# A change to a kernel

A Trainium2 kernel in raw Bass. Each change is traced through the code before it is run; then its result is given, and at the end why.

## The inputs

From the reference program:

~~~python
kernel_name = 'mk_xattn_ffn_d1_seqx_r8_5c8827'
~~~

The reference program's inputs, by name, type and shape:

~~~text
x: float32 [1, 1024, 128]
ctx_1024: float32 [1, 6404, 128]
L0_xattn_w_cq: float32 [128]
L0_xattn_b_cq: float32 []
L0_xattn_w_c: float32 [128]
L0_xattn_b_c: float32 []
L0_xattn_w_q: float32 [128]
L0_xattn_b_q: float32 []
L0_xattn_W_l: float32 [128, 512]
L0_xattn_b_l: float32 [128]
L0_ffn_wr: float32 [128, 8]
L0_ffn_br: float32 [8]
L0_ffn_w1: float32 [8, 128, 512]
L0_ffn_b1: float32 [8, 512]
L0_ffn_w2: float32 [8, 512, 128]
L0_ffn_b2: float32 [8, 128]
~~~

## The kernel

This version passes the check below. Parts that the changes do not touch are left out, as marked.

~~~python
import concourse.bass as bass
from concourse import mybir
from contextlib import ExitStack
import math
F32 = mybir.dt.float32
F16 = mybir.dt.float16
I32 = mybir.dt.int32
ACT = mybir.ActivationFunctionType
ALU = mybir.AluOpType
AX = mybir.AxisListType
P = 128
def build(nc, x, ctxT, w3, b3, wlT, b_l, wr, br, w1, b1, w2, b2, out):
    N, D = x.shape
    Q = ctxT.shape[1]
    E, _, F = w1.shape
    T = N // P
    QT = -(-Q // P)
    QP = QT * P
    FC = F // P
    CH = 512
    NCH = -(-Q // CH)
    GR = 2 * CH
    NG = -(-Q // GR)
    TW = GR // P
    TAILP = QP - (NG - 1) * GR
    QE = Q - (NG - 1) * GR
    GS = 16.0
    LIFT = 14 * math.log(2.0)
# ... lines 29 to 39 stand in the diff
    RING = 3
    FILLS = -(-NB // RING)
    BATCHES = ((0, 3), (3, 7), (7, 11), (11, NB))
    XRE = E * F + (F + D) + (F + D) // 2
    AHEAD = 5
    SLOTS = 8
    PARTS = 4
    BANKS = 3
# ... lines 48 to 53 left out
    with es:
        def sb(name, shape, dt=F32):
            return es.enter_context(nc.sbuf_tensor(name, shape, dt))
        def sem(name):
            return es.enter_context(nc.semaphore(name))
        tri = sb("tri", [P, E, E])
# ... lines 60 to 62 left out
        wp = sb("wp", [P, 4, E * F], F16)
# ... lines 64 to 67 left out
        S = sb("S", [P, SLOTS, GR])
# ... lines 69 to 78 left out
        ones = sb("ones", [P, P])
# ... lines 80 to 82 left out
        before = sb("before", [P, P], F16)
        ones16 = sb("ones16", [P, P], F16)
        stageT = sb("stageT", [P, Q])
# ... lines 86 to 103 left out
        eb = sb("eb", [P, T])
        es1 = sb("es1", [P, 1])
        warm = sb("warm", [P, 3])
        Bi = sb("Bi", [P, 1])
        q2c = sb("q2c", [P, 1])
# ... lines 109 to 122 stand in the diff
        qT_flat = qT[:, :, :, :].rearrange("p n a w -> p (n a w)")
        aT, caT = qT_flat[:, 0:2 * N].bitcast(F32), qT_flat[:, 2 * N:4 * N].bitcast(F32)
        pay = qT_flat[:, 4 * N:4 * N + 2 * T * ROW].bitcast(F32).rearrange("p (t w) -> p t w", w=ROW)
        at = [0]
        late = S[:, 3:SLOTS, :].rearrange("p s w -> p (s w)")
        def carve(n, dt=F32):
            at[0] += n
# ... lines 130 to 146 stand in the diff
        x2n = pay[:, :, 0:D]
# ... lines 148 to 158 stand in the diff
        psS = [es.enter_context(nc.psum_tensor(f"psS{i}", [P, GR], F32)) for i in range(BANKS)]
        psX = es.enter_context(nc.psum_tensor("psX", [P, CH], F32))
        psO = es.enter_context(nc.psum_tensor("psO", [P, CH], F32))
        psA = [psO, psX]
        x_landed = sem("x_landed")
# ... lines 164 to 211 left out
        x2n_ready = sem("x2n_ready")
# ... lines 213 to 216 left out
        chosen_ready = sem("chosen_ready")
        ranks_in_psum = sem("ranks_in_psum")
        dve_chain = sem("dve_chain")
        route_consts = sem("route_consts")
# ... lines 221 to 226 left out
        tokens_ready = sem("tokens_ready")
        experts_ready = sem("experts_ready")
        pos_ready = sem("pos_ready")
        rows_sent = sem("rows_sent")
        rows_landed = [sem(f"rows_landed{g}") for g in range(len(BATCHES))]
        rest_landed = [sem(f"rest_landed{g}") for g in range(len(BATCHES))]
        block_w_landed = [sem(f"block_w_landed{k}") for k in range(WSLOTS)]
        chosen_rows = sem("chosen_rows")
        xT_in_psum = sem("xT_in_psum")
        xT_high = sem("xT_high")
        xT_low = sem("xT_low")
        h_in_psum = sem("h_in_psum")
        h_high = sem("h_high")
        h_full = sem("h_full")
        h_low = sem("h_low")
        y_in_psum = sem("y_in_psum")
        y_part = sem("y_part")
        y_ready = sem("y_ready")
# ... lines 245 to 261 stand in the diff
        aT_psum = [psS[2][:, 0:CH], psS[2][:, CH:GR], psS[2][:, CH:GR], psO[:, 0:P]]
        z_psum = [psS[0][:, 0:CH], psS[1][:, 0:CH], psO[:, P:P + D]]
        x2T_psum = [psS[2][:, 0:CH], psS[2][:, CH:GR]]
# ... lines 265 to 270 stand in the diff
        def columns(n):
            w = cols(n, GR)[1] - n * GR
            buf = qT[:, n, :, :] if n < NG - 1 else qTend[:, :, :]
            return buf[:, 0, 0:w], buf[:, 1, 0:w]
        def rows_of(n):
            k = len(tiles(n))
# ... lines 277 to 296 left out
        def block_w(b):
            k = b % WSLOTS
            return spare[k // (WSLOTS // 2)][:, k % (WSLOTS // 2) * 4 * F:(k % (WSLOTS // 2) + 1) * 4 * F]\
                .rearrange("p (a f) -> p a f", f=F)
        @block.sync
        def _(sp):
            sp.dma_start(x_sb[:, :, :], x.rearrange("(t p) d -> p t d", p=P)).then_inc(x_landed, 16)
            for n in range(NG):
                a, b = cols(n, GR)
                sp.dma_start(stageT[:, a:b], ctxT[:, a:b]).then_inc(qT_landed[n], 16)
            sp.dma_start(blr[:, :], b_l.rearrange("(o d) -> o d", o=1).broadcast_to([P, D])).then_inc(late_landed, 16)
            sp.dma_start(brs[:, :], br.rearrange("(o d) -> o d", o=1).broadcast_to([P, E])).then_inc(late_landed, 16)
            sp.dma_start(wrs[:, :], wr).then_inc(late_landed, 16)
            sp.dma_start(wl[:, :, :], wlT.rearrange("(k p) o -> p k o", p=P)).then_inc(late_landed, 16)
            for n in (0, 2, 1, 3, 5, 4, 6):
                sp.wait_ge(qTh_ready, n + 1)
                if n in DVE_LOW:
                    sp.wait_ge(qTl_ready, DVE_LOW.index(n) + 1)
                else:
                    sp.wait_ge(qTl_pool_ready, POOL_LOW.index(n) + 1)
                src, dst = rows_of(n)
                sp.dma_start_transpose(dst, src).then_inc(qn_landed[n], 16)
            def transpose(t, e):
                wait_low(sp, t, e)
                if t > 0:
                    sp.wait_ge(pv_done, (t - 1) * NG + e + 1)
                src, _, _, dst = piece(t, e)
                sp.dma_start_transpose(dst, src).then_inc(pT_landed[e], 16)
# ... lines 325 to 328 left out
            def load_w2(k):
                n = E // H
                sp.dma_start(stageT[:, k * WC:(k + 1) * WC].rearrange("p (e k d) -> p e k d", k=FC, d=D),
                             w2[k * n:(k + 1) * n].rearrange("e (k p) d -> p e k d", p=P)).then_inc(w_landed[H + k], 16)
# ... lines 333 to 335 left out
            for r in (0, 32):
                sp.dma_start(b12f[r:r + E, 0:F], b1).then_inc(b12_landed, 16)
                sp.dma_start(b12f[r:r + E, F:F + D], b2).then_inc(b12_landed, 16)
            for e in range(1, NG):
                transpose(0, e)
            sp.dma_start(x_re, x.rearrange("(t p) d -> p t d", p=P)).then_inc(x_re_landed, 16)
# ... lines 342 to 350 left out
            sp.wait_ge(empty_ready, 2)
            for k in range(FILLS):
                k0, k1 = k * RING, min((k + 1) * RING, NB)
                sp.dma_start(xs[k0 * P:k1 * P, :].rearrange("(k p) w -> p k w", p=P),
                             empty[:, :].unsqueeze(1).broadcast_to([P, k1 - k0, ROW])).then_inc(slots_emptied, 16)
            expert_reg = [sp.alloc_register(f"expert{j}") for j in range(NB)]
            sp.wait_ge(w_low, T)
            sp.wait_ge(experts_ready, 1)
            sp.reg_load(expert_reg[0:FIRST], bexp[0:1, 0:FIRST])
# ... lines 360 to 366 stand in the diff
                sp.dma_start(rows[:, s0:s1, a:b],
# ... lines 368 to 397 stand in the diff
            nc.gpsimd.memset(ones[:, :], 1.0).then_inc(consts_ready, 1)
            pool.wait_ge(consts_ready, 2)
            nc.gpsimd.affine_select(out=idf[:, :], in_=idf[:, :], compare_op=ALU.not_equal, fill=1.0, base=0,
                                    pattern=[[-1, P]], channel_multiplier=1).then_inc(consts_ready, 1)
            nc.gpsimd.memset(qTend[:, :, :], 0.0).then_inc(consts_ready, 1)
            nc.gpsimd.memset(Ptail[:, :, :], 0.0).then_inc(consts_ready, 1)
            for n in POOL_LOW:
                pool.wait_ge(qTh_ready, n + 1)
                hi, lo = columns(n)
                for a in range(0, GR, CHUNK):
                    r = slice(a, a + CHUNK)
                    last = nc.gpsimd.tensor_tensor(lo[:, r], stageT[:, n * GR + a:n * GR + a + CHUNK], hi[:, r],
                                                   ALU.subtract)
# ... lines 411 to 414 left out
            def then(ins):
                step[0] += 1
                ins.then_inc(route_consts, 1)
                pool.wait_ge(route_consts, step[0])
            def numbers(dst, n, pattern, base=0):
# ... lines 420 to 426 stand in the diff
                                         pattern=[[1, E], [-1, E]], channel_multiplier=0))
            then(nc.gpsimd.memset(ones16[:, :], 1.0))
            then(nc.gpsimd.affine_select(out=before[:, :], in_=ones16[:, :], compare_op=ALU.is_gt, fill=0.0, base=0,
                                         pattern=[[1, P]], channel_multiplier=-1))
            then(nc.gpsimd.iota(token[:, :], pattern=[[P, T]], base=0, channel_multiplier=1))
            then(nc.gpsimd.tensor_copy(row_no[:, :], token[:, 0:1]))
            then(nc.gpsimd.tensor_scalar(row_no[32:64, :], row_no[32:64, :], -32.0, None, ALU.add))
            def low_piece(t, e):
                pool.wait_ge(high_done, t * NG + e + 1)
                _, hi, lo, _ = piece(t, e)
# ... lines 437 to 442 left out
            nc.gpsimd.tensor_scalar(g32[:, CH:N], cT[:, CH:N], vecs16[:, 0:1], vecs16[:, 1:2], ALU.mult,
                                    ALU.add).then_inc(late_g_ready, 1)
            pool.wait_ge(late_g_ready, 1)
            nc.gpsimd.tensor_copy(gh[:, CH:N], g32[:, CH:N]).then_inc(late_gh_ready, 1)
            pool.wait_ge(late_gh_ready, 1)
            nc.gpsimd.tensor_tensor(gl[:, CH:N], g32[:, CH:N], gh[:, CH:N], ALU.subtract).then_inc(late_gl_ready, 1)
            low_piece(0, 3)
            pool.wait_ge(b12_landed, 64)
            then(nc.gpsimd.memset(b12[:, :], 0.0))
            then(nc.gpsimd.tensor_copy(b12[0:E, :], b12f[0:E, :]))
            then(nc.gpsimd.tensor_copy(b12t[32:32 + E, :], b12f[32:32 + E, :]))
            nc.gpsimd.tensor_tensor(b12[32:32 + E, :], b12f[32:32 + E, :], b12t[32:32 + E, :],
                                    ALU.subtract).then_inc(b12_ready, 1)
            pool.wait_ge(b12_ready, 1)
            nc.gpsimd.memset(empty[:, :], 0.0).then_inc(empty_ready, 1)
# ... lines 458 to 467 stand in the diff
                pool.wait_ge(w_landed[n], 16)
                if n == H:
                    pool.wait_ge(w_low, H)
                for a in range(0, WC, CHUNK):
                    last = nc.gpsimd.tensor_copy(parts[:, 0, at + a:at + a + CHUNK], src[:, a:a + CHUNK])
                last.then_inc(w_high, 1)
                pool.wait_ge(w_high, n + 1)
                for a in range(0, WC, CHUNK):
                    last = nc.gpsimd.tensor_tensor(parts[:, 1, at + a:at + a + CHUNK], src[:, a:a + CHUNK],
                                                   parts[:, 0, at + a:at + a + CHUNK], ALU.subtract)
# ... lines 478 to 481 left out
            nc.gpsimd.tensor_tensor(x_re, x_re, blr[:, :].unsqueeze(1).broadcast_to([P, T, D]),
                                    ALU.add).then_inc(x_re_ready, 1)
# ... lines 484 to 486 left out
                low_piece(t, 3)
                for n in splits[t]:
                    split(n)
            for e in (1, 3, 5):
# ... lines 491 to 506 stand in the diff
                                        oob_is_err=False).then_inc(y_landed, 16)
            pool.wait_ge(y_landed, 16 * NB)
        @block.scalar
        def _(act):
# ... lines 511 to 516 left out
            nc.scalar.activation(warm[:, 0:1], ones[:, 0:1], ACT.Sqrt)
            deviation(1, 0, H)
            for n in range(NG):
# ... lines 520 to 523 left out
                nc.scalar.copy(columns(n)[0], stageT[:, a:b]).then_inc(qTh_ready, 1)
            act.wait_ge(cT_in_psum, 1)
            act.wait_ge(g_ready, 2)
            nc.scalar.copy(cT[:, 0:CH], cT_psum[0][:, :]).then_inc(cT_ready, 1)
# ... lines 528 to 533 left out
            nc.scalar.copy(cT[:, CH:N], cT_psum[1][:, :]).then_inc(cT_ready, 1)
# ... lines 535 to 539 left out
            def high(t, e):
# ... lines 541 to 548 left out
                _, hi, _, _ = piece(t, e)
                nc.scalar.copy(hi, slot(t, e)).then_inc(high_done, 1)
# ... lines 551 to 562 left out
            for t in range(H, TA):
                nc.scalar.activation(x2n[:, t, :], x1[:, t, :], ACT.Identity, bias=sc1[:, t:t + 1],
                                     scale=rstd[:, t:t + 1]).then_inc(x2n_act_ready, 1)
            for g, (a, b) in enumerate(((0, H), (H, TA))):
                act.wait_ge(x2T_in_psum, g + 1)
                nc.scalar.copy(x2T[:, a * P:b * P], x2T_psum[g][:, 0:(b - a) * P]).then_inc(x2T_ready, 1)
# ... lines 569 to 576 stand in the diff
                act.wait_ge(xT_in_psum, g + 1)
                nc.scalar.copy(xTp[:, 0, s0:s1, :], psXT[g % 2][:, 0:(s1 - s0) * P].rearrange("p (b w) -> p b w", w=P))\
                    .then_inc(xT_high, 1)
            def hidden(b):
                i = b % RING
                act.wait_ge(h_in_psum, b + 1)
                if b >= RING:
                    act.wait_ge(y_in_psum, b - RING + 1)
# ... lines 585 to 591 stand in the diff
                hidden(b)
        @block.vector
        def _(dve):
            chain = [0]
            def link(ins):
                chain[0] += 1
                ins.then_inc(dve_chain, 1)
                dve.wait_ge(dve_chain, chain[0])
# ... lines 600 to 607 left out
            def variance(t0, t1):
                r = slice(t0, t1)
                nc.vector.tensor_scalar(sc2[:, r], mv[:, r, 1], EPS, None, ALU.add).then_inc(var_ready, 1)
# ... lines 611 to 619 left out
            def normalise(src, dst, t0, t1, done):
                variance(t0, t1)
                deviation(t0, t1)
                for t in range(t0, t1):
                    nc.vector.tensor_scalar(dst[:, t, :], src[:, t, :], mv[:, t, 0:1], rstd[:, t:t + 1],
                                            ALU.subtract, ALU.mult).then_inc(done, 1)
# ... lines 626 to 629 left out
            nc.vector.tensor_scalar(vecs16[:, :], vecs[:, 0:2], GS, None, ALU.mult).then_inc(vecs16_ready, 1)
            dve.wait_ge(vecs16_ready, 1)
            nc.vector.tensor_copy(b3r[:, :], b3s[:, :].broadcast_to([3, T])).then_inc(g_ready, 1)
# ... lines 633 to 636 left out
            nc.vector.tensor_tensor(gl[:, 0:CH], g32[:, 0:CH], gh[:, 0:CH], ALU.subtract).then_inc(g_ready, 1)
            def low_qT(n):
# ... lines 639 to 641 left out
                nc.vector.tensor_tensor(lo, stageT[:, a:b], hi, ALU.subtract).then_inc(qTl_ready, 1)
            def scores(u, n):
                dve.wait_ge(scores_in_psum, u * NG + n + 1)
                past = u * (NG - 1) + n - SLOTS
                if past == -1:
                    dve.wait_ge(c_late_ready, T - H)
# ... lines 648 to 657 left out
            def row_max(u):
                dve.wait_ge(scores_out, (u + 1) * NG)
                nc.vector.tensor_reduce(out=mx[:, u:u + 1], in_=mxp[:, :], axis=AX.X, op=ALU.max).then_inc(max_parts, 1)
                dve.wait_ge(max_parts, u + 1)
                nc.vector.tensor_scalar(negb[:, u:u + 1], mx[:, u:u + 1], -1.0, LIFT,
                                        ALU.mult, ALU.add).then_inc(negb_ready, 1)
            def low(t, e):
# ... lines 665 to 667 left out
                _, hi, lo, _ = piece(t, e)
                nc.vector.tensor_tensor(lo, slot(t, e), hi, ALU.subtract).then_inc(low_done, 1)
            def attended(t):
                acc = psA[t % 2]
                nc.vector.tensor_reduce(out=Ls[:, :], in_=Lp[:, t * NG:(t + 1) * NG], axis=AX.X,
                                        op=ALU.add).then_inc(o_small, 1)
# ... lines 674 to 677 left out
                nc.vector.tensor_scalar(otmp[:, :], acc[:, 0:D], Li[:, :], None, ALU.mult).then_inc(o_small, 1)
                dve.wait_ge(o_small, 3 * t + 3)
                nc.vector.scalar_tensor_tensor(out=a_sb[:, t * D:(t + 1) * D], in0=acc[:, D:2 * D],
                                               scalar=Li[:, :], in1=otmp[:, :], op0=ALU.mult,
                                               op1=ALU.add).then_inc(o_out, 1)
# ... lines 683 to 690 left out
            nc.vector.scalar_tensor_tensor(out=sc1[:, H:T], in0=mv[:, H:T, 0], scalar=-1.0, in1=rstd[:, H:T],
                                           op0=ALU.mult, op1=ALU.mult).then_inc(shift_ready, 1)
# ... lines 693 to 698 left out
            for u in range(1, T):
# ... lines 700 to 708 left out
                if u == 1:
                    dve.wait_ge(row_term_in_psum, 1)
                    nc.vector.tensor_copy(row_term[:, :], psX[:, 0:T]).then_inc(row_term_ready, 1)
            low(T - 2, NG - 1)
            def transposed(g):
# ... lines 714 to 718 left out
                nc.vector.tensor_tensor(caT[:, a:b], aT[:, a:b], cT[:, a:b], ALU.mult).then_inc(caT_ready, 1)
# ... lines 720 to 730 left out
            nc.vector.tensor_reduce(out=m1[:, :], in_=Mrow[:, :], axis=AX.X, op=ALU.max).then_inc(m1_ready, 1)
# ... lines 732 to 734 left out
            nc.vector.tensor_reduce(out=m2[:, :], in_=psS[1][0:1, 0:P], axis=AX.X, op=ALU.max).then_inc(m2_ready, 1)
            transposed(0)
            dve.wait_ge(top_in_psum, 1)
            nc.vector.tensor_scalar(nM[:, :], psS[0][:, CH:CH + 1], -1.0, None, ALU.mult).then_inc(nM_ready, 1)
# ... lines 739 to 745 left out
            nc.vector.scalar_tensor_tensor(out=wc2[:, :], in0=wl[:, 3, :], scalar=q2c[:, :], in1=wl[:, 0, :],
                                           op0=ALU.mult, op1=ALU.add).then_inc(wc2_ready, 1)
# ... lines 748 to 756 left out
            nc.vector.scalar_tensor_tensor(out=sc1[:, H:TA], in0=mv[:, H:TA, 0], scalar=-1.0, in1=rstd[:, H:TA],
                                           op0=ALU.mult, op1=ALU.mult).then_inc(shift_ready, 1)
            for t in range(H):
                nc.vector.tensor_scalar(x2n[:, t, :], x1[:, t, :], mv[:, t, 0:1], rstd[:, t:t + 1],
                                        ALU.subtract, ALU.mult).then_inc(x2n_ready, 1)
            attended(T - 1)
            transposed(3)
            iob = iota_e[:, :].unsqueeze(1)
            def best(logits, t0, t1):
                n, r = t1 - t0, slice(t0, t1)
                io = iob.broadcast_to([P, n, E])
                logit = logits.rearrange("p (t e) -> p t e", e=E)
                link(nc.vector.tensor_reduce(out=rmx[:, r], in_=logit, axis=AX.X, op=ALU.max))
                link(nc.vector.tensor_tensor(cand[:, r, :], logit,
                                             rmx[:, r].unsqueeze(2).broadcast_to([P, n, E]), ALU.is_lt))
                link(nc.vector.scalar_tensor_tensor(out=cand[:, r, :], in0=cand[:, r, :], scalar=float(E), in1=io,
                                                    op0=ALU.mult, op1=ALU.add))
                link(nc.vector.tensor_reduce(out=rmx[:, r], in_=cand[:, r, :], axis=AX.X, op=ALU.min))
                return io, rmx[:, r].unsqueeze(2).broadcast_to([P, n, E])
# ... lines 776 to 786 stand in the diff
                                         nblk[:, :].unsqueeze(1).broadcast_to([P, E, E]), ALU.mult))
# ... lines 788 to 808 stand in the diff
                nc.vector.tensor_tensor(xTp[:, 1, s0:s1, :],
                                        psXT[g % 2][:, 0:(s1 - s0) * P].rearrange("p (b w) -> p b w", w=P),
                                        xTp[:, 0, s0:s1, :], ALU.subtract).then_inc(xT_low, 1)
            def hidden_low(b):
                i = b % RING
                dve.wait_ge(h_full, b + 1)
                nc.vector.tensor_tensor(hp[:, i, 1, :], hf[:, i, :], hp[:, i, 0, :], ALU.subtract).then_inc(h_low, 1)
# ... lines 816 to 841 stand in the diff
                if b >= 1:
                    finish_half(b - 1)
# ... lines 844 to 855 stand in the diff
            def turn_c(h):
                for t in range(h * H, (h + 1) * H):
                    if h == 0:
                        pe.wait_ge(c_ready, t + 1)
                    else:
                        pe.wait_ge(c_late_ready, t - H + 1)
                    last = nc.tensor.transpose(cT_psum[h][:, (t - h * H) * P:(t - h * H + 1) * P], c_sb[:, t, :],
# ... lines 863 to 865 left out
            def scores(u, c):
# ... lines 867 to 870 left out
                dst = bank(u, n)[:, (c % 2) * CH:(c % 2) * CH + b - a]
# ... lines 872 to 904 left out
            for c in range(NCH):
                if c % 2 == 0 and c // 2 in DVE_LOW:
                    pe.wait_ge(qTl_ready, DVE_LOW.index(c // 2) + 1)
                elif c % 2 == 0:
                    pe.wait_ge(qTl_pool_ready, POOL_LOW.index(c // 2) + 1)
# ... lines 910 to 933 left out
            def linear_a(g):
# ... lines 935 to 939 left out
                for t in range(t0, t1):
                    k = t // H if t < T - 1 else 2
                    dst = z_psum[k][:, (t - GROUPS[k][0]) * D:(t - GROUPS[k][0] + 1) * D]
                    r = slice(t * P, (t + 1) * P)
                    nc.tensor.matmul(dst, aT[:, r], wl[:, 1, :], start=(t == GROUPS[k][0]), stop=False,
                                     skip_group_check=True)
# ... lines 946 to 953 left out
            def turn_x2():
                for g, (t0, t1) in enumerate(((0, H), (H, TA))):
                    if g == 0:
                        pe.wait_ge(x2n_ready, H)
                    else:
                        pe.wait_ge(x2n_act_ready, TA - H)
# ... lines 960 to 963 left out
            def router():
                pe.wait_ge(late_landed, 16 * NLATE)
                nc.tensor.matmul(router_psum.rearrange("p (t e) -> p t e", e=E), ones[0:1, :],
                                 brs[0:1, :].unsqueeze(1).broadcast_to([1, TA, E]), start=True, stop=False,
                                 skip_group_check=True)
# ... lines 969 to 985 left out
            nc.tensor.transpose(psS[1][0:1, 0:P], m1[:, :], idf[:, :]).then_inc(m1T_in_psum, 1)
# ... lines 987 to 1004 left out
                weighted(T - 1, e)
            turn_x2()
            turn_a(3)
            router()
# ... lines 1009 to 1015 stand in the diff
                                 oneh[:, t, :].unsqueeze(1).broadcast_to([P, TA - 1 - t, E]),
                                 start=False, stop=(t == TA - 2), skip_group_check=True)
# ... lines 1018 to 1061 stand in the diff
            def down(b):
                i = b % RING
                if b >= RING:
                    pe.wait_ge(y_ready, b - RING + 1)
                pe.wait_ge(h_high, b + 1)
                for f in range(FC):
                    nc.tensor.matmul(psY[i].rearrange("p (a d) -> p a d", a=2), hp[:, i, 0, f * P:(f + 1) * P],
                                     weights(b)[:, 2:4, f * P:(f + 1) * P],
                                     start=(f == 0), stop=False, skip_group_check=True)
                nc.tensor.matmul(psY[i][:, 0:D], bias_rows(b), b12[:, F:F + D], start=False, stop=False, skip_group_check=True)
                pe.wait_ge(h_low, b + 1)
                for f in range(FC):
                    last = nc.tensor.matmul(psY[i][:, 0:D], hp[:, i, 1, f * P:(f + 1) * P],
                                            weights(b)[:, 2, f * P:(f + 1) * P],
                                            start=False, stop=(f == FC - 1), skip_group_check=True)
                last.then_inc(y_in_psum, 1)
# ... lines 1078 to 1096 stand in the diff
    import concourse.bacc as _bacc
    from concourse import mybir as _mybir
    from concourse.bass_utils import run_bass_kernel_spmd as _run
    a = {k: _np.asarray(v) for k, v in inputs.items()}
    arrays = {
        "in_x": a["x"][0],
        "in_ctxT": a["ctx_1024"][0].T,
        "in_w3": _np.stack([a["L0_xattn_w_cq"], a["L0_xattn_w_q"], a["L0_xattn_w_c"]], axis=1),
# ... lines 1105 to 1122 left out
~~~

## The check

Each version is built for the chip and then run in the instruction-level simulator with its race detector on. The run must end, and the outputs must be finite and agree with the reference within bounds. A version can fail by a data race, a semaphore race, a deadlock, NaN or inf, wrong values, a read of memory that it has not written, or a refusal by the build. The simulator fills memory that was never written with NaN and refuses most reads of bytes that still belong to an earlier tile.

## Change 1, to the kernel above

~~~diff
--- before.py
+++ after.py
@@ -29,11 +29,10 @@
     EPS = 1e-5
     WC = E * F // (T // 2)
     TA = T - 1
-    NB = TA + E - 1
-    NBLK = E + NB
-    ROUTE_CONSTS = 19
+    NB = T + E - 1
+    ROUTE_CONSTS = 16
     WSLOTS = 12
-    FIRST = 2
+    FIRST = 4
     NSMALL, NLATE = 2, 4
     ROW = 2 * D + 1
     NOWHERE = 1 << 20
@@ -109,14 +108,13 @@
         wrs = sb("wrs", [P, E])
         brs = sb("brs", [P, E])
         iota_e = sb("iota_e", [P, E])
-        kedge = sb("kedge", [P, E, TA])
+        kedge = sb("kedge", [P, E, T])
         slot_no = sb("slot_no", [P, NB, E])
         row_no = sb("row_no", [P, 1])
         token = sb("token", [P, T], I32)
         wc2 = gh[:, 0:2 * D].bitcast(F32)
         x_re = stageT[:, XRE:XRE + N].rearrange("p (t d) -> p t d", d=D)
         b12 = stageT[:, XRE + N:XRE + N + (F + D) // 2].bitcast(F16)
-        pick = stageT[:, E * F:E * F + E * P // 2].bitcast(F16).rearrange("p (e w) -> p e w", w=P)
         empty = stageT[:, E * F + E * P // 2:E * F + E * P // 2 + ROW]
         ints = stageT[:, XRE - NB * E:XRE].bitcast(I32)
         w1raw = w2p[:, :, :].rearrange("p a n -> p (a n)").bitcast(F32)
@@ -130,17 +128,19 @@
             got = late[:, at[0] - n:at[0]]
             return got.bitcast(dt) if dt != F32 else got
         rows = carve(NB * ROW).rearrange("p (b w) -> p b w", w=ROW)
-        more = carve(E * TA).rearrange("p (a b) -> p a b", b=TA)
+        more = carve(E * T).rearrange("p (a b) -> p a b", b=T)
         below = carve(E * E).rearrange("p (a b) -> p a b", b=E)
         rank = carve(TA * E).rearrange("p (a b) -> p a b", b=E)
         cand = carve(T * E).rearrange("p (a b) -> p a b", b=E)
-        mask = carve(E)
-        chosen = carve(NB // 2, F16)
+        chosen = carve((NB + 1) // 2, F16)
         past = carve(NB * E).rearrange("p (a b) -> p a b", b=E)
-        oneh = carve(TA * E // 2, F16).rearrange("p (a b) -> p a b", b=E)
+        hit = carve(NB * E).rearrange("p (a b) -> p a b", b=E)
+        oneh = carve(T * E // 2, F16).rearrange("p (a b) -> p a b", b=E)
         nblk, sblk, eblk = carve(E), carve(E), carve(E)
-        posf, rmx, bexpf = carve(TA), carve(T), carve(NB)
-        pos, bexp = carve(TA, I32), carve(NB, I32)
+        nall, extra, ahead, shift = carve(E), carve(E), carve(E), carve(E)
+        place, over, opened, worth = carve(E), carve(E), carve(E), carve(E)
+        posf, rmx, bexpf, fix = carve(T), carve(T), carve(NB), carve(NB)
+        pos, bexp, bexp_all = carve(T, I32), carve(NB, I32), carve(NB, I32)
         parts_ring = Phl[:, :, :, :].rearrange("p r a w -> p (r a w)")
         spare = [PT[:, :, :].rearrange("p j c -> p (j c)"), qn[:, :, :].rearrange("p j d -> p (j d)")]
         hp = parts_ring[:, 0:RING * 2 * F].rearrange("p (r a f) -> p r a f", r=RING, a=2)
@@ -148,11 +148,10 @@
         x1 = pay[:, :, D:2 * D]
         x2T = S[:, 0, :]
         hf = parts_ring[:, RING * 2 * F:RING * 4 * F].bitcast(F32).rearrange("p (r f) -> p r f", f=F)
-        xTp = S[:, 1:3, :].rearrange("p r w -> p (r w)")[:, 0:(NB + 1) * P].bitcast(F16)\
+        xTp = S[:, 1:3, :].rearrange("p r w -> p (r w)")[:, 0:NB * P].bitcast(F16)\
             .rearrange("p (a b w) -> p a b w", a=2, w=P)
         yf = stageT[:, 0:NB * D].rearrange("p (b d) -> p b d", d=D)
         yt = stageT[:, NB * D:(NB + RING) * D].rearrange("p (r d) -> p r d", d=D)
-        y7 = stageT[:, (NB + RING) * D:(NB + RING + E) * D].rearrange("p (e d) -> p e d", d=D)
         x_sb = S[:, SLOTS - 1, :].rearrange("p (t d) -> p t d", d=D)
         b12f = stageT[0:40, E * F:E * F + F + D]
         b12t = stageT[0:40, E * F + F + D:E * F + F + D + (F + D) // 2].bitcast(F16)
@@ -245,17 +244,16 @@
         y_landed = sem("y_landed")
         x7T_in_psum = sem("x7T_in_psum")
         x7T_ready = sem("x7T_ready")
-        x7T_high = sem("x7T_high")
-        x7T_low = sem("x7T_low")
         router7_in_psum = sem("router7_in_psum")
-        mask_ready = sem("mask_ready")
-        out7_landed = sem("out7_landed")
+        chosen7_ready = sem("chosen7_ready")
+        ranks7_in_psum = sem("ranks7_in_psum")
+        pos7_ready = sem("pos7_ready")
         xs = nc.dram_tensor("rows_by_expert", [NB * P, ROW], F32).ap()
         block = es.enter_context(nc.Block())
         psH = [psS[i][:, 0:CH] for i in range(RING)]
         psY = [psS[i][:, CH:CH + 2 * D] for i in range(RING)]
         psXT = [psX, psO]
-        X_TURN = [E - 1, E + 1] + [E + s0 - 3 for s0, _ in BATCHES[2:]]
+        X_TURN = [0, 1] + [s0 - 3 for s0, _ in BATCHES[2:]]
         H = T // 2
         GROUPS = ((0, H), (H, T - 1), (T - 1, T))
         TURNS = ((0, H), (H, T - 2), (T - 2, T - 1), (T - 1, T))
@@ -265,6 +263,7 @@
         cT_psum = [psO, psX]
         router_psum = psS[0][:, CH:CH + TA * E]
         rank_psum, count_psum = psS[0][:, 0:TA * E], psS[1][:, 0:E]
+        rank7_psum, count7_psum = psS[1][:, 2 * E:3 * E], psS[1][:, 4 * E:5 * E]
         x7T_psum, router7_psum = psO[:, 2 * P:3 * P], psX[:, 0:E]
         POOL_LOW = (0, 2, 3, 5)
         DVE_LOW = [n for n in range(NG) if n not in POOL_LOW]
@@ -360,7 +359,7 @@
             ex = [sp.snap(r, min_val=0, max_val=E - 1) for r in expert_reg[0:FIRST]]
             def fetch(b):
                 if b >= WSLOTS:
-                    sp.wait_ge(y_in_psum, E + b - WSLOTS + 1)
+                    sp.wait_ge(y_in_psum, b - WSLOTS + 1)
                 sp.dma_start(block_w(b), wp[:, :, bass.ds(ex[b] * F, F)]).then_inc(block_w_landed[b % WSLOTS], 16)
             def block_rows(g, a, b, done):
                 s0, s1 = BATCHES[g]
@@ -368,30 +367,27 @@
                              xs[s0 * P:s1 * P, a:b].rearrange("(b p) w -> p b w", p=P)).then_inc(done[g], 16)
             for b in range(FIRST):
                 fetch(b)
-            sp.reg_load(expert_reg[FIRST:NB], bexp[0:1, FIRST:NB])
+            sp.wait_ge(experts_ready, 2)
+            sp.reg_load(expert_reg[FIRST:NB], bexp_all[0:1, FIRST:NB])
             ex += [sp.snap(r, min_val=0, max_val=E - 1) for r in expert_reg[FIRST:NB]]
-            sp.wait_ge(rows_sent, 16 * TA)
+            sp.wait_ge(rows_sent, 16 * T)
             block_rows(0, 0, D, rows_landed)
             block_rows(1, 0, D, rows_landed)
-            fetch(2)
+            fetch(4)
             block_rows(0, D, ROW, rest_landed)
-            fetch(3)
+            fetch(5)
             block_rows(1, D, ROW, rest_landed)
-            fetch(4)
-            fetch(5)
+            fetch(6)
             block_rows(2, 0, D, rows_landed)
-            fetch(6)
+            fetch(7)
             block_rows(2, D, ROW, rest_landed)
-            fetch(7)
             fetch(8)
+            fetch(9)
             block_rows(3, 0, D, rows_landed)
-            fetch(9)
+            fetch(10)
             block_rows(3, D, ROW, rest_landed)
-            for b in range(10, NB):
+            for b in range(11, NB):
                 fetch(b)
-            sp.wait_ge(y_ready, E)
-            sp.dma_start(out[TA * P:N, :], y7[:, E - 1, :]).then_inc(out7_landed, 16)
-            sp.wait_ge(out7_landed, 16)
         @block.gpsimd
         def _(pool):
             nc.gpsimd.memset(idf[:, :], 0.0).then_inc(consts_ready, 1)
@@ -420,7 +416,7 @@
                 then(nc.gpsimd.iota(ints[:, 0:n], pattern=pattern, base=base, channel_multiplier=0))
                 then(nc.gpsimd.tensor_copy(dst, ints[:, 0:n]))
             numbers(iota_e[:, :], E, [[1, E]])
-            numbers(kedge[:, :, :].rearrange("p e k -> p (e k)"), E * TA, [[0, E], [P, TA]])
+            numbers(kedge[:, :, :].rearrange("p e k -> p (e k)"), E * T, [[0, E], [P, T]])
             numbers(slot_no[:, :, :].rearrange("p b e -> p (b e)"), NB * E, [[P, NB], [0, E]])
             then(nc.gpsimd.memset(tri[:, :, :], float(P)))
             then(nc.gpsimd.affine_select(out=tri[:, :, :], in_=tri[:, :, :], compare_op=ALU.is_gt, fill=0.0, base=0,
@@ -458,10 +454,6 @@
             pool.wait_ge(empty_ready, 1)
             nc.gpsimd.iota(empty[:, 2 * D:ROW].bitcast(I32), pattern=[[0, 1]], base=NOWHERE,
                            channel_multiplier=0).then_inc(empty_ready, 1)
-            then(nc.gpsimd.memset(pick[:, :, :], 0.0))
-            for r in (0, 32):
-                then(nc.gpsimd.affine_select(out=pick[:, :, :], in_=pick[:, :, :], compare_op=ALU.not_equal, fill=1.0,
-                                             base=-r, pattern=[[-1, E], [0, P]], channel_multiplier=1))
             def split(n):
                 parts, raw, at = (w1p, w1raw, n * WC) if n < H else (w2p, stageT, (n - H) * WC)
                 src = raw[:, at:at + WC]
@@ -491,16 +483,19 @@
                 low_piece(T - 1, e)
             pool.wait_ge(x2n_ready, H)
             pool.wait_ge(x2n_act_ready, TA - H)
-            nc.gpsimd.tensor_copy(pay[:, 0:TA, 2 * D:ROW].bitcast(I32),
-                                  token[:, 0:TA].unsqueeze(2)).then_inc(tokens_ready, 1)
+            nc.gpsimd.tensor_copy(pay[:, :, 2 * D:ROW].bitcast(I32),
+                                  token[:, :].unsqueeze(2)).then_inc(tokens_ready, 1)
             pool.wait_ge(tokens_ready, 1)
             pool.wait_ge(slots_emptied, 16 * FILLS)
             pool.wait_ge(pos_ready, 1)
-            for t in range(TA):
+            for t in range(T):
+                if t == TA:
+                    pool.wait_ge(x2n_ready, H + 1)
+                    pool.wait_ge(pos7_ready, 1)
                 pool.indirect_dma_start(out=xs, out_offset=bass.IndirectOffsetOnAxis(ap=pos[:, t:t + 1], axis=0),
                                         in_=pay[:, t, :], in_offset=None).then_inc(rows_sent, 16)
             for b in range(NB):
-                pool.wait_ge(y_ready, E + b + 1)
+                pool.wait_ge(y_ready, b + 1)
                 pool.indirect_dma_start(out=out, out_offset=bass.IndirectOffsetOnAxis(
                                             ap=rows[:, b, 2 * D:ROW].bitcast(I32), axis=0),
                                         in_=yf[:, b, :], in_offset=None, bounds_check=N - 1,
@@ -569,8 +564,6 @@
             deviation(4, TA, T)
             nc.scalar.activation(warm[:, 2:3], es1[:, :], ACT.Gelu)
             act.wait_ge(x7T_in_psum, 1)
-            nc.scalar.copy(xTp[:, 0, NB, :], x7T_psum).then_inc(x7T_high, 1)
-            act.wait_ge(x7T_low, 1)
             nc.scalar.copy(x2T[:, TA * P:N], x7T_psum).then_inc(x7T_ready, 1)
             def x_high(g):
                 s0, s1 = BATCHES[g]
@@ -585,7 +578,7 @@
                     act.wait_ge(h_low, b - RING + 1)
                 nc.scalar.activation(hp[:, i, 0, :], psH[i], ACT.Gelu).then_inc(h_high, 1)
                 nc.scalar.activation(hf[:, i, :], psH[i], ACT.Gelu).then_inc(h_full, 1)
-            for b in range(NBLK):
+            for b in range(NB):
                 for g, (s0, _) in enumerate(BATCHES):
                     if b == X_TURN[g]:
                         x_high(g)
@@ -776,11 +769,11 @@
             dve.wait_ge(route_consts, ROUTE_CONSTS)
             dve.wait_ge(router_in_psum, 1)
             io, first = best(router_psum, 0, TA)
-            nc.vector.tensor_tensor(oneh[:, :, :], io, first, ALU.is_equal).then_inc(chosen_ready, 1)
+            nc.vector.tensor_tensor(oneh[:, 0:TA, :], io, first, ALU.is_equal).then_inc(chosen_ready, 1)
             residual(2)
             statistics(x1, TA, T)
             dve.wait_ge(ranks_in_psum, 1)
-            link(nc.vector.tensor_tensor(more[:, :, :], count_psum.unsqueeze(2).broadcast_to([P, E, TA]),
+            link(nc.vector.tensor_tensor(more[:, :, :], count_psum.unsqueeze(2).broadcast_to([P, E, T]),
                                          kedge[:, :, :], ALU.is_gt))
             link(nc.vector.tensor_reduce(out=nblk[:, :], in_=more[:, :, :], axis=AX.X, op=ALU.add))
             link(nc.vector.tensor_tensor(below[:, :, :], tri[:, :, :],
@@ -788,21 +781,49 @@
             link(nc.vector.tensor_reduce(out=sblk[:, :], in_=below[:, :, :], axis=AX.X, op=ALU.add))
             link(nc.vector.tensor_tensor(rank[:, :, :], rank_psum.rearrange("p (t e) -> p t e", e=E),
                                          sblk[:, :].unsqueeze(1).broadcast_to([P, TA, E]), ALU.add))
-            link(nc.vector.tensor_tensor(rank[:, :, :], rank[:, :, :], oneh[:, :, :], ALU.mult))
-            link(nc.vector.tensor_reduce(out=posf[:, :], in_=rank[:, :, :], axis=AX.X, op=ALU.add))
-            nc.vector.tensor_copy(pos[:, :], posf[:, :]).then_inc(pos_ready, 1)
+            link(nc.vector.tensor_tensor(rank[:, :, :], rank[:, :, :], oneh[:, 0:TA, :], ALU.mult))
+            link(nc.vector.tensor_reduce(out=posf[:, 0:TA], in_=rank[:, :, :], axis=AX.X, op=ALU.add))
+            nc.vector.tensor_copy(pos[:, 0:TA], posf[:, 0:TA]).then_inc(pos_ready, 1)
             normalise(x1, x2n, TA, T, x2n_ready)
             link(nc.vector.scalar_tensor_tensor(out=eblk[:, :], in0=nblk[:, :], scalar=float(P), in1=sblk[:, :],
                                                 op0=ALU.mult, op1=ALU.add))
             link(nc.vector.tensor_tensor(past[:, :, :], eblk[:, :].unsqueeze(1).broadcast_to([P, NB, E]),
                                          slot_no[:, :, :], ALU.is_le))
-            dve.wait_ge(x7T_high, 1)
-            nc.vector.tensor_tensor(xTp[:, 1, NB, :], x7T_psum, xTp[:, 0, NB, :], ALU.subtract).then_inc(x7T_low, 1)
             link(nc.vector.tensor_reduce(out=bexpf[:, :], in_=past[:, :, :], axis=AX.X, op=ALU.add))
             nc.vector.tensor_scalar(bexp[:, :], bexpf[:, :], float(E - 1), None, ALU.min).then_inc(experts_ready, 1)
-            dve.wait_ge(route_consts, ROUTE_CONSTS)
-            link(nc.vector.tensor_scalar(bexpf[:, :], bexpf[:, :], float(E - 1), None, ALU.min))
-            nc.vector.tensor_scalar(chosen[:, :], bexpf[:, :], row_no[:, :], None, ALU.is_equal).then_inc(chosen_rows, 1)
+            dve.wait_ge(router7_in_psum, 1)
+            io, first = best(router7_psum, TA, T)
+            nc.vector.tensor_tensor(oneh[:, TA:T, :], io, first, ALU.is_equal).then_inc(chosen7_ready, 1)
+            dve.wait_ge(ranks7_in_psum, 1)
+            link(nc.vector.tensor_tensor(more[:, :, :], count7_psum.unsqueeze(2).broadcast_to([P, E, T]),
+                                         kedge[:, :, :], ALU.is_gt))
+            link(nc.vector.tensor_reduce(out=nall[:, :], in_=more[:, :, :], axis=AX.X, op=ALU.add))
+            link(nc.vector.tensor_tensor(extra[:, :], nall[:, :], nblk[:, :], ALU.subtract))
+            link(nc.vector.tensor_tensor(below[:, :, :], tri[:, :, :],
+                                         extra[:, :].unsqueeze(1).broadcast_to([P, E, E]), ALU.mult))
+            link(nc.vector.tensor_reduce(out=ahead[:, :], in_=below[:, :, :], axis=AX.X, op=ALU.add))
+            link(nc.vector.scalar_tensor_tensor(out=shift[:, :], in0=ahead[:, :], scalar=eblk[:, E - 1:E],
+                                                in1=eblk[:, :], op0=ALU.add, op1=ALU.subtract))
+            link(nc.vector.tensor_tensor(place[:, :], rank7_psum, sblk[:, :], ALU.add))
+            link(nc.vector.tensor_tensor(over[:, :], place[:, :], eblk[:, :], ALU.is_ge))
+            link(nc.vector.tensor_tensor(over[:, :], over[:, :], shift[:, :], ALU.mult))
+            link(nc.vector.tensor_tensor(place[:, :], place[:, :], over[:, :], ALU.add))
+            link(nc.vector.tensor_tensor(place[:, :], place[:, :], oneh[:, TA, :], ALU.mult))
+            link(nc.vector.tensor_reduce(out=posf[:, TA:T], in_=place[:, :], axis=AX.X, op=ALU.add))
+            nc.vector.tensor_copy(pos[:, TA:T], posf[:, TA:T]).then_inc(pos7_ready, 1)
+            link(nc.vector.tensor_scalar(opened[:, :], ahead[:, :], eblk[:, E - 1:E], None, ALU.add))
+            link(nc.vector.scalar_tensor_tensor(out=worth[:, :], in0=iota_e[:, :], scalar=-float(E), in1=extra[:, :],
+                                                op0=ALU.add, op1=ALU.mult))
+            link(nc.vector.tensor_tensor(hit[:, :, :], opened[:, :].unsqueeze(1).broadcast_to([P, NB, E]),
+                                         slot_no[:, :, :], ALU.is_equal))
+            link(nc.vector.tensor_tensor(hit[:, :, :], hit[:, :, :],
+                                         worth[:, :].unsqueeze(1).broadcast_to([P, NB, E]), ALU.mult))
+            link(nc.vector.tensor_reduce(out=fix[:, :], in_=hit[:, :, :], axis=AX.X, op=ALU.add))
+            link(nc.vector.tensor_tensor(fix[:, :], fix[:, :], bexpf[:, :], ALU.add))
+            nc.vector.tensor_scalar(bexp_all[:, :], fix[:, :], float(E - 1), None, ALU.min).then_inc(experts_ready, 1)
+            link(nc.vector.tensor_scalar(fix[:, :], fix[:, :], float(E - 1), None, ALU.min))
+            nc.vector.tensor_scalar(chosen[:, 0:NB], fix[:, :], row_no[:, :], None, ALU.is_equal)\
+                .then_inc(chosen_rows, 1)
             def x_low(g):
                 s0, s1 = BATCHES[g]
                 dve.wait_ge(xT_high, g + 1)
@@ -816,26 +837,14 @@
             def finish_half(b):
                 dve.wait_ge(y_in_psum, b + 1)
                 half, t = psY[b % RING][:, D:2 * D], yt[:, b % RING, :]
-                if b >= E:
-                    g = [s0 <= b - E < s1 for s0, s1 in BATCHES].index(True)
-                    dve.wait_ge(rest_landed[g], 16)
-                    nc.vector.tensor_tensor(t, half, rows[:, b - E, D:2 * D], ALU.add).then_inc(y_part, 1)
-                    return
-                dve.wait_ge(mask_ready, 1)
-                dve.wait_ge(y_ready, b)
-                nc.vector.scalar_tensor_tensor(out=t, in0=half, scalar=mask[:, b:b + 1],
-                                               in1=x1[:, TA, :] if b == 0 else y7[:, b - 1, :],
-                                               op0=ALU.mult, op1=ALU.add).then_inc(y_part, 1)
+                dve.wait_ge(rest_landed[[s0 <= b < s1 for s0, s1 in BATCHES].index(True)], 16)
+                nc.vector.tensor_tensor(t, half, rows[:, b, D:2 * D], ALU.add).then_inc(y_part, 1)
             def finish(b):
                 dve.wait_ge(y_in_psum, b + 1)
                 dve.wait_ge(y_part, b + 1)
                 half, t = psY[b % RING][:, 0:D], yt[:, b % RING, :]
-                if b >= E:
-                    nc.vector.tensor_tensor(yf[:, b - E, :], half, t, ALU.add).then_inc(y_ready, 1)
-                    return
-                nc.vector.scalar_tensor_tensor(out=y7[:, b, :], in0=half, scalar=mask[:, b:b + 1], in1=t,
-                                               op0=ALU.mult, op1=ALU.add).then_inc(y_ready, 1)
-            for b in range(NBLK):
+                nc.vector.tensor_tensor(yf[:, b, :], half, t, ALU.add).then_inc(y_ready, 1)
+            for b in range(NB):
                 for g, (s0, _) in enumerate(BATCHES):
                     if b == X_TURN[g]:
                         x_low(g)
@@ -844,12 +853,8 @@
                 hidden_low(b)
                 if b >= 1:
                     finish(b - 1)
-                if b == 0:
-                    dve.wait_ge(router7_in_psum, 1)
-                    io, first = best(router7_psum, TA, T)
-                    nc.vector.tensor_tensor(mask[:, :].unsqueeze(1), io, first, ALU.is_equal).then_inc(mask_ready, 1)
-            finish_half(NBLK - 1)
-            finish(NBLK - 1)
+            finish_half(NB - 1)
+            finish(NB - 1)
         @block.tensor
         def _(pe):
             pe.wait_ge(consts_ready, 3)
@@ -1009,7 +1014,7 @@
             linear_a(3)
             linear_c(2)
             pe.wait_ge(chosen_ready, 1)
-            nc.tensor.matmul(rank_psum, before[:, :], oneh[:, :, :].rearrange("p t e -> p (t e)"),
+            nc.tensor.matmul(rank_psum, before[:, :], oneh[:, 0:TA, :].rearrange("p t e -> p (t e)"),
                              start=True, stop=False, skip_group_check=True)
             for t in range(TA - 1):
                 nc.tensor.matmul(rank_psum[:, (t + 1) * E:TA * E], ones16[:, :],
@@ -1018,44 +1023,58 @@
             for t in range(TA):
                 last = nc.tensor.matmul(count_psum, ones16[:, :], oneh[:, t, :], start=(t == 0), stop=(t == TA - 1))
             last.then_inc(ranks_in_psum, 1)
+            for t in range(TA):
+                nc.tensor.matmul(rank7_psum, ones16[:, :], oneh[:, t, :], start=(t == 0), stop=False,
+                                 skip_group_check=True)
+            for t in range(TA):
+                nc.tensor.matmul(count7_psum, ones16[:, :], oneh[:, t, :], start=(t == 0), stop=False,
+                                 skip_group_check=True)
+            nc.tensor.matmul(router7_psum, ones[0:1, :], brs[0:1, :], start=True, stop=False, skip_group_check=True)
+            filler = ones[:, :].bitcast(F16)
+            def fill(n):
+                for _ in range(n):
+                    nc.tensor.matmul(psS[2][:, 0:CH], filler[:, 0:P],
+                                     filler.unsqueeze(1).broadcast_to([P, 2, 2 * P]), start=True, stop=True)
+            fill(8)
             pe.wait_ge(x2n_ready, H + 1)
             nc.tensor.transpose(x7T_psum, x2n[:, TA, :], idf[:, :]).then_inc(x7T_in_psum, 1)
-            def router_last():
-                pe.wait_ge(x7T_ready, 1)
-                nc.tensor.matmul(router7_psum, ones[0:1, :], brs[0:1, :], start=True, stop=False)
-                nc.tensor.matmul(router7_psum, x2T[:, TA * P:N], wrs[:, :], start=False, stop=True)\
-                    .then_inc(router7_in_psum, 1)
+            pe.wait_ge(x7T_ready, 1)
+            nc.tensor.matmul(router7_psum, x2T[:, TA * P:N], wrs[:, :], start=False, stop=True,
+                             skip_group_check=True).then_inc(router7_in_psum, 1)
+            pe.wait_ge(chosen7_ready, 1)
+            nc.tensor.matmul(rank7_psum, before[:, :], oneh[:, TA, :], start=False, stop=True, skip_group_check=True)
+            nc.tensor.matmul(count7_psum, ones16[:, :], oneh[:, TA, :], start=False, stop=True,
+                             skip_group_check=True).then_inc(ranks7_in_psum, 1)
+            fill(14)
+            pe.wait_ge(rows_sent, 16 * TA)
+            fill(6)
+            pe.wait_ge(rows_sent, 16 * T)
+            fill(8)
             def turn(g):
                 s0, s1 = BATCHES[g]
                 pe.wait_ge(rows_landed[g], 16)
-                if g == 0:
-                    pe.wait_ge(mask_ready, 1)
                 if g >= 2:
                     pe.wait_ge(xT_low, g - 1)
                 for b in range(s0, s1):
                     last = nc.tensor.transpose(psXT[g % 2][:, (b - s0) * P:(b - s0 + 1) * P], rows[:, b, 0:D], idf[:, :])
                 last.then_inc(xT_in_psum, 1)
             def weights(b):
-                return wp[:, :, b * F:(b + 1) * F] if b < E else block_w(b - E)
+                return block_w(b)
             def bias_rows(b):
-                return pick[:, b, :] if b < E else chosen[:, b - E:b - E + 1].broadcast_to([P, P])
+                return chosen[:, b:b + 1].broadcast_to([P, P])
             def up(b):
-                i, j = b % RING, b - E if b >= E else NB
-                if b >= E:
-                    g = [s0 <= j < s1 for s0, s1 in BATCHES].index(True)
-                    pe.wait_ge(xT_low, g + 1)
-                    pe.wait_ge(block_w_landed[j % WSLOTS], 16 * (j // WSLOTS + 1))
-                    pe.wait_ge(chosen_rows, 1)
-                else:
-                    pe.wait_ge(x7T_low, 1)
+                i = b % RING
+                pe.wait_ge(xT_low, [s0 <= b < s1 for s0, s1 in BATCHES].index(True) + 1)
+                pe.wait_ge(block_w_landed[b % WSLOTS], 16 * (b // WSLOTS + 1))
+                pe.wait_ge(chosen_rows, 1)
                 if b >= RING:
                     pe.wait_ge(h_full, b - RING + 1)
                 for f in range(FC):
                     dst = psH[i][:, f * P:(f + 1) * P]
                     w_h, w_l = (weights(b)[:, a, f * P:(f + 1) * P] for a in range(2))
-                    nc.tensor.matmul(dst, w_h, xTp[:, 0, j, :], start=True, stop=False)
-                    nc.tensor.matmul(dst, w_h, xTp[:, 1, j, :], start=False, stop=False)
-                    nc.tensor.matmul(dst, w_l, xTp[:, 0, j, :], start=False, stop=False)
+                    nc.tensor.matmul(dst, w_h, xTp[:, 0, b, :], start=True, stop=False)
+                    nc.tensor.matmul(dst, w_h, xTp[:, 1, b, :], start=False, stop=False)
+                    nc.tensor.matmul(dst, w_l, xTp[:, 0, b, :], start=False, stop=False)
                     last = nc.tensor.matmul(dst, b12[:, f * P:(f + 1) * P],
                                             bias_rows(b), start=False, stop=True)
                 last.then_inc(h_in_psum, 1)
@@ -1078,19 +1097,16 @@
             pe.wait_ge(b12_ready, 1)
             pe.wait_ge(route_consts, ROUTE_CONSTS)
             pe.wait_ge(w_low, T)
+            turn(0)
             up(0)
-            router_last()
+            turn(1)
             up(1)
-            for b in range(NBLK):
-                if b == E - 2:
-                    turn(0)
+            for b in range(NB):
                 for g, (s0, _) in enumerate(BATCHES):
-                    if g >= 2 and b == E + s0 - 5:
+                    if g >= 2 and b == s0 - 5:
                         turn(g)
-                if b + 2 < NBLK:
+                if b + 2 < NB:
                     up(b + 2)
-                if b == E - 2:
-                    turn(1)
                 down(b)
 def kernel(**inputs):
     import numpy as _np
~~~

### Trace

1. Hunks in order.
 - Constants: `NB` goes from TA+E-1 to T+E-1, `ROUTE_CONSTS` from 19 to 16, `FIRST` from 2 to 4; `NBLK` is dropped.
 - SBUF: `kedge` widens to T; `pick` and `y7` go; the `late` carve gains `hit`, `nall`, `extra`, `ahead`, `shift`, `place`, `over`, `opened`, `worth`, `fix`, `bexp_all`; `xTp` loses its extra block.
 - Semaphores: `chosen7_ready`, `ranks7_in_psum`, `pos7_ready` replace `x7T_high`, `x7T_low`, `mask_ready`, `out7_landed`.
 - PSUM: `rank7_psum` and `count7_psum` in `psS[1]`.
 - SP: fetches shift, a second register load from `bexp_all`, no separate output store for the last tile.
 - Pool: no `pick`; the token copy and row scatter cover all T tiles.
 - ACT: loops to NB; the x7T high half goes.
 - DVE: places the last tile after the first seven.
 - PE: `rank7`, `count7`, fillers, then uniform expert blocks.

2. Is 16 the right `ROUTE_CONSTS`? `numbers` runs three times with two steps each, giving 6. `tri` memset and select give 8, `ones16` and `before` 10, `token` 11, the two `row_no` steps 13. The two `b12` steps and the `b12t` copy are memset, copy, copy: 16. The removed `pick` block had one memset and two selects, so 19 becomes 16. The count agrees.

3. Sizes, with T=8 and E=8 as the code's seven-plus-one tile structure and 14 or 15 blocks suggest: NB is 15. `late` holds 5*1024 = 5120 words. With D=128, `rows` takes 15*257 = 3855. The rest: more 64, below 64, rank 56, cand 64, chosen 8, past 120, hit 120, oneh 32, three E vectors 24, eight E vectors 64, posf 8, rmx 8, bexpf 15, fix 15, pos 8, bexp 15, bexp_all 15. The sum is 700, total 4555, below 5120. `xTp` needs 15*128 = 1920 words of 2048. `chosen` has 16 halves and is read as 0:NB. These fit.

4. Does SP read expert numbers before they exist? `experts_ready` 1 covers `bexp[0:4]`. `experts_ready` 2 comes with `bexp_all`, and SP waits for 2 before loading entries 4 to 14. With at least seven full tiles, the first seven-tile allocation has at least seven blocks, so blocks 0 to 3 keep their expert when extras are placed after `eblk[:, E-1]`. Closed by both waits.

5. Slot reuse: block 12 uses weight slot 0 and waits `y_in_psum` 1; block 14 waits 3. `up(12)` waits `block_w_landed[0]` at 32. These match. `X_TURN` is [0, 1, 4, 8]; `turn(2)` occurs at b=2 and `turn(3)` at b=6. In the second, `xT_low` 2 is produced by DVE at turn b=1, before DVE needs `xT_high` 4. No cycle appears in these lines. `up(2)` at b=0 needs batch 0 only, and block 3 is reached at b=1, after `turn(1)`.

6. Late payload: Pool waits `x2n_ready` H+1 and `pos7_ready` before scatter t=7. The token column for tile 7 is copied earlier but is disjoint from x2n columns 0:D. `x1` in columns D:2D is produced by `residual(2)`, before DVE's normalise and `x2n_ready` H+1. That wait closes the read.

7. Fillers: `ones` as F16 has 256 columns per partition, broadcast to 512 moving elements. Output is `psS[2][:, 0:CH]`, 512 fp32, one bank. The x2T reader there has been consumed by the router path; `up(2)` restarts the bank later. The 2-D output against a 3-D moving operand has equal element counts.

8. PSUM placement of the new accumulators. `psS[1]` is two banks wide. `count_psum` is columns 0:8, `rank7_psum` 16:24, `count7_psum` 32:40. All lie below column 512, so all are in one 2 KiB bank, over all four quadrants since the stationary operand has 128 columns.

9. Can PE touch that bank while DVE reads it? PE issues `last.then_inc(ranks_in_psum, 1)` and continues directly with `rank7_psum` writes. DVE waits `ranks_in_psum` and then reads `count_psum`. No printed wait keeps these apart. The bytes are disjoint, but the Trainium skill's PSUM page says collisions are by bank and quadrant, not by address. The overlap in time is possible: DVE first runs `residual(2)` and `statistics`, while PE issues fourteen tiny matmuls. This stays a possible bank conflict dependent on timing.

10. Accumulation flags. For `rank7`, t=0 has `start=(t == 0)`, t=1..6 add. Afterwards `rank7` holds the per-expert count of the first seven tiles, with its bits set. The group is not finished: its last matmul comes after `chosen7_ready`. Next, `count7` t=0 has `start=True` in the same bank. What happens to the bits of columns 16:24? By the Trainium skill's PSUM page, a first matmul clears bits over the whole bank in the written quadrants, leaving the data. So `rank7`'s bits become clear while its seven-tile sum remains.

11. Does anything set them again before use? `count7` t=1..6 write columns 32:40 only. `router7_psum` is in `psX`, the fillers in `psS[2]`, the transpose in `psO`. None write columns 16:24. Then `matmul(rank7_psum, before, oneh[:, TA, :], start=False, stop=True)` finds clear bits and overwrites. `rank7` becomes the rank within tile 7 alone. `count7` has no later start behind it and is right. `skip_group_check` does not remove the clear.

12. Follow it. For a token of tile 7 with expert e, suppose 100 earlier tokens chose e and 3 earlier ones in tile 7. The intended place is sblk+103; the computed one is sblk+3. `over` is 0 there, so `pos` is sblk+3, a slot already assigned to an earlier token of e. Both scatters write that row of `xs`. Tile 7's scatter is issued last; Pool has no wait on `rows_sent` between them.

13. Consequence at the output: one payload survives per row. Its token number, x2n and x1 travel together, so the surviving token gets a correct result. The displaced token number appears in no row; slot sblk+103 keeps NOWHERE and is dropped by `bounds_check=N - 1`. No other printed instruction writes `out`; the former `out7` store was for tile 7 only. Up to 128 rows of `out` are never written. By the check's stated rule unwritten memory holds NaN, so NaN stands in the output. If the output buffer began as zeros, the same rows would be finite and wrong.

14. Ranking. The lost accumulation is certain on every schedule, and its effect is unwritten output rows: NaN under the stated fill. A report of the unordered same-row scatters or of the shared bank in step 9 could precede it, but depends on how dynamic addresses and timing are judged. The forecast is NaN in the output, with a race report or finite wrong values as alternatives.

Verdict before the run: it produces NaN or inf (chance of passing: 5 in 100).

### Result

The version failed with a data race.

~~~text
PsumBankConflict: PSUM bank conflict (core 0): DVE READ(psS1) and the earlier PE WRITE(psS1) both use PSUM bank 2, partitions 0-31, and nothing orders them: the earlier instruction is PE instruction #1231 and engine DVE is only synchronized with PE instructions through #1217.
Prior Instruction I-3224 :  PE Matmult out=[dt.float32@psS1_set+32:[[1024, 128], [1, 8]]] in=[dt.float16@S_set+14894:[[16384, 128], [1, 8]], dt.float16@ones16_set:[[128, 128], [1, 128]]] start_tensor_calc=False stop_tensor_calc=False tile_size=(128, 128) tile_position=(0, 0) 
Current Instruction I-1606 : DVE TensorTensor wait:S[ranks_in_psum]>=1 out=[dt.float32@S_set+6927:[[8192, 128], [1, 64]]] in=[dt.float32@psS1_set:[[1024, 128], [1, 8], [0, 8]], dt.float32@kedge_set:[[64, 128], [1, 64]]] op=AluOpType.is_gt  update:S[dve_chain]++1
~~~

## Trying a fix

Step 9 found it: #1231, writing `psS1+32`, is the last of fourteen matmuls after #1217; DVE reads `count_psum`. Steps 10 and 11 hold too. A repair needs a bank idle after `chosen_ready`, and one start. Likewise unordered: PE's partial `rows_sent` wait against tile 7's scatter.

~~~diff
--- before.py
+++ after.py
@@ -264,5 +264,5 @@
         router_psum = psS[0][:, CH:CH + TA * E]
         rank_psum, count_psum = psS[0][:, 0:TA * E], psS[1][:, 0:E]
-        rank7_psum, count7_psum = psS[1][:, 2 * E:3 * E], psS[1][:, 4 * E:5 * E]
+        rank7_psum, count7_psum = psS[0][:, CH + 2 * E:CH + 3 * E], psS[0][:, CH + 4 * E:CH + 5 * E]
         x7T_psum, router7_psum = psO[:, 2 * P:3 * P], psX[:, 0:E]
         POOL_LOW = (0, 2, 3, 5)
@@ -493,4 +493,5 @@
                     pool.wait_ge(x2n_ready, H + 1)
                     pool.wait_ge(pos7_ready, 1)
+                    pool.wait_ge(rows_sent, 16 * TA)
                 pool.indirect_dma_start(out=xs, out_offset=bass.IndirectOffsetOnAxis(ap=pos[:, t:t + 1], axis=0),
                                         in_=pay[:, t, :], in_offset=None).then_inc(rows_sent, 16)
@@ -1028,5 +1029,5 @@
                                  skip_group_check=True)
             for t in range(TA):
-                nc.tensor.matmul(count7_psum, ones16[:, :], oneh[:, t, :], start=(t == 0), stop=False,
+                nc.tensor.matmul(count7_psum, ones16[:, :], oneh[:, t, :], start=False, stop=False,
                                  skip_group_check=True)
             nc.tensor.matmul(router7_psum, ones[0:1, :], brs[0:1, :], start=True, stop=False, skip_group_check=True)
~~~

DVE has finished reading `router_psum` before `chosen_ready`, so its bank is free until `down(0)`, which follows `chosen_rows`. The start of `rank7_psum` clears the bits for both groups, and `count7_psum` then overwrites first and adds afterwards. The Pool wait puts the eighth scatter's increments after the seven counted ones and adds no cycle. Left-out users of that bank, or a fault in the expert blocks that the early stop hid, remain the risk. Chance of passing: 80 in 100.

The patched version passed the check.

The pass confirms that the three edits together end the reported conflict, with no NaN and no semaphore race; no hunk was run alone, and the patched version was not run on a chip. It cures the fault: `count_psum` keeps its bank to itself while DVE reads it, and one start serves both groups. It gives up one overlap: Pool issues the eighth scatter after the first seven have landed. The fillers and the tile-7 placement stay. An idle bank was one way, not the only one: a PE wait for DVE's read of `count_psum`, placed before the new matmuls, would order that pair too.

## Why change 1 failed

Two rules bear on the case, both on the Trainium skill's PSUM page. The first explains the reported failure; the second explains the fault of steps 10 and 11, which no run reported. Two engines on one bank and quadrant must be ordered, even at disjoint bytes. A first matmul clears the written-bits of the whole bank in the quadrants it writes, so of two groups open in one bank and quadrant only the first issued may start.

Before change 1, PE went from `last.then_inc(ranks_in_psum, 1)` to `pe.wait_ge(x2n_ready, H + 1)`. DVE raises that count in `normalise`, after its linked read of `count_psum`. Change 1 put new matmuls ahead of that wait, in the bank being read. In the patched version the wait on `chosen_ready` protects them, since DVE has read `router_psum` by then.

A chip would be at risk too: by that page, overlapping accesses raise `PSUM_COLLISION` and mostly give a colliding reader wrong data. Whether the two overlap in time there is not run.

The trace in hindsight. Step 9 found the pair, then called it "a possible bank conflict dependent on timing"; step 14 ranked it below NaN. That assumed the detector needs overlap in time. It asks for an ordering, and step 9 had already shown none. The read of `count_psum` also comes long before any output is checked, so the bank conflict should have led the forecast.

Steps 10 and 11 stand by the PSUM page. The patched version lacks that fault: only `rank7_psum` has a start. The NaN of step 13 was never seen in a run.

No step visited `pe.wait_ge(rows_sent, 16 * TA)`. In the failing version the eighth scatter's increments are ordered neither after that wait nor after the increments it counts, so they race with it. The wait gates only fillers. No run reported this race; the Pool wait in the patched version puts the eighth scatter's increments after the counted ones.

To carry over. When new PSUM accumulators share a bank and quadrant with one that another engine reads, look for an order between that read and the new writes, in either direction. If none exists, forecast the bank conflict first, however small the time window or disjoint the columns.
